# A change to a kernel

A Trainium2 kernel in raw Bass. Each change is traced through the code before it is run; then its result is given, and at the end why.

## The inputs

The reference program's inputs, by name, type and shape:

~~~text
x: float32 [32, 128, 128]
ctx_768: float32 [32, 128, 96]
mask_BxS2_bk0: bool [32, 128]
L0_attn_Wq: float32 [128, 128]
L0_attn_bq: float32 [128]
L0_attn_Wk: float32 [128, 128]
L0_attn_bk: float32 [128]
L0_attn_Wv: float32 [128, 128]
L0_attn_bv: float32 [128]
L0_attn_Wo: float32 [128, 128]
L0_attn_bo: float32 [128]
L0_xattn_Wq: float32 [128, 128]
L0_xattn_bq: float32 [128]
L0_xattn_Wk: float32 [96, 128]
L0_xattn_bk: float32 [128]
L0_xattn_Wv: float32 [96, 128]
L0_xattn_bv: float32 [128]
L0_xattn_Wo: float32 [128, 128]
L0_xattn_bo: float32 [128]
L0_ffn_router_w: float32 [128, 8]
L0_ffn_router_b: float32 [8]
L0_ffn_routed_w1: float32 [8, 128, 64]
L0_ffn_routed_w3: float32 [8, 128, 64]
L0_ffn_routed_w2: float32 [8, 64, 128]
L0_ffn_shared_w1: float32 [2, 128, 64]
L0_ffn_shared_w3: float32 [2, 128, 64]
L0_ffn_shared_w2: float32 [2, 64, 128]
L1_attn_W_attn: float32 [128, 384]
L1_attn_b_attn: float32 [384]
L1_attn_W_proj: float32 [128, 128]
L1_attn_b_proj: float32 [128]
L1_xattn_ln_x_g: float32 [96]
L1_xattn_ln_x_b: float32 [96]
L1_xattn_ln_l_g: float32 [128]
L1_xattn_ln_l_b: float32 [128]
L1_xattn_qn_g: float32 [64]
L1_xattn_kn_g: float32 [64]
L1_xattn_Wq: float32 [128, 128]
L1_xattn_Wkv: float32 [256, 96]
L1_xattn_Wlkv: float32 [256, 128]
L1_xattn_Wo: float32 [128, 128]
L1_xattn_bo: float32 [128]
L1_ffn_router_w: float32 [128, 8]
L1_ffn_router_b: float32 [8]
L1_ffn_w1: float32 [8, 128, 512]
L1_ffn_b1: float32 [8, 512]
L1_ffn_w2: float32 [8, 512, 128]
L1_ffn_b2: float32 [8, 128]
~~~

## The kernel

This version passes the check below. Parts that the changes do not touch are left out, as marked.

~~~python
from contextlib import ExitStack
import math
import numpy as np
import concourse.bass as bass
from concourse import mybir
F32, F32R, U8, I32 = mybir.dt.float32, mybir.dt.float32r, mybir.dt.uint8, mybir.dt.int32
ACT, ALU, AX = mybir.ActivationFunctionType, mybir.AluOpType, mybir.AxisListType
P = 128
B, D, DC = 32, 128, 96
H, DH = 16, 8
GB = 4
NG = B // GB
GT = GB * P
# ... lines 14 to 25 left out
ROW = P + 2
BLANKS = 4
NOWHERE = 1 << 20
AW = ["q", "q2", "k", "k2", "v", "o"]
ATT = {"self": 0, "cross": 1, "causal": 2}
N_WEIGHTS = 3 * len(AW) * P
COL_LATENT = 3 * 4
COL_V0 = COL_LATENT + 6
COL_RELU = COL_V0 + 1
# ... lines 35 to 42 left out
C_ID, C_ONES, C_MASK = 0, P, 5 * P
# ... lines 44 to 62 left out
def phase_semaphores(nc, ctx, phase, kind):
    numbers = sorted(nc.free_semaphores)[-2 * PHASE_SEMS:]
    own, other = (numbers[i * PHASE_SEMS:(i + 1) * PHASE_SEMS] for i in (phase % 2, 1 - phase % 2))
    free = iter(own)
    def sem(name):
        return ctx.enter_context(nc.semaphore(f"{kind}_{name}", num=next(free)))
    return sem, range(other[0], other[-1] + 1)
def batch_columns(tile, it, n):
    return tile[:, bass.ds(it * (8 * P) + n * P, P)]
def load_setup(nc, x, weights, cols, rows, consts, later, sb, sem, ready, routed):
    with ExitStack() as ctx:
        staged = ctx.enter_context(nc.sbuf_tensor("staged_consts", [P, N_CONST_R], F32))
        staged_w = ctx.enter_context(nc.sbuf_tensor("staged_weights", [P, N_WEIGHTS], F32))
        block = ctx.enter_context(nc.Block())
# ... lines 77 to 80 left out
        def _(sp):
            def load_group(sp, G, done):
                sp.dma_start(sb["x"][:, G * GT:(G + 1) * GT].rearrange("p (b d) -> p b d", d=D),
                             x[G * GB:(G + 1) * GB].rearrange("b p d -> p b d")).then_inc(done, 16)
            sp.dma_start(staged[:, :], consts[:, 0:N_CONST_R]).then_inc(consts_in, 16)
            load_group(sp, 0, x_in)
            sp.dma_start(staged_w[:, :], weights).then_inc(weights_in, 16)
            load_group(sp, 1, x_in)
            for G in range(2, NG):
                load_group(sp, G, ready["x"])
            for name, tile, src in later:
                sp.dma_start(sb[tile][:, :], src).then_inc(ready[name], 16)
            sp.wait_ge(blank_made, 2)
            sp.dma_start(routed.rearrange("(p n r) c -> p n (r c)", p=P, r=BLANKS),
                         sb["blank"][:, :, :].rearrange("p r c -> p (r c)").unsqueeze(1)
                         .broadcast_to([P, N_ROUTED // (P * BLANKS), BLANKS * ROW])).then_inc(ready["blank"], 16)
            sp.wait_ge(x_in, 32)
        @block.gpsimd
        def _(pool):
            pool.memset(sb["head_ones"][:, :, :], 0.0).then_inc(ones_zero, 1)
            pool.memset(sb["blank"][:, :, :], 0.0).then_inc(blank_made, 1)
            pool.wait_ge(blank_made, 1)
            pool.memset(sb["blank"][:, :, P].bitcast(I32), NOWHERE).then_inc(blank_made, 1)
            for m in sb["maxes"]:
                pool.memset(m[:, :], 0.0)
            for v in sb["v"]:
                pool.memset(v[:, :, :, :], 0.0)
            pool.wait_ge(ones_zero, 1)
            for j in range(U):
                pool.memset(sb["head_ones"][:, j, DH * j:DH * (j + 1)], 1.0)
        @block.scalar
        def _(act):
            act.dma_start(sb["const"][:, :], consts[:, N_CONST_R:N_CONST]).then_inc(rows_in, 16)
            act.dma_start(sb["cols"][:, :], cols).then_inc(rows_in, 16)
            act.dma_start(sb["rows"][:, :], rows).then_inc(rows_in, 16)
            w_out = weights.rearrange("p (a n c) -> p a n c", n=len(AW), c=P)[:, :, AW.index("o"), :]
            act.dma_start(sb["w_out"][:, :].rearrange("p (a c) -> p a c", c=P), w_out).then_inc(rows_in, 16)
            act.wait_ge(consts_in, 16)
            act.activation(sb["const_r"][:, :], staged[:, :], ACT.Copy)
            act.activation(sb["ident"][:, :], staged[:, C_ID:C_ID + P], ACT.Copy)
        @block.vector
        def _(dve):
# ... lines 123 to 126 left out
            for name in "qk":
# ... lines 128 to 130 left out
                bias, partner_bias = sb["cols"][:, c:c + 1], sb["cols"][:, c + 1:c + 2]
                dve.tensor_tensor(w, w, table(C_TURN, P), ALU.mult).then_inc(turned, 1)
                dve.tensor_tensor(partner, partner, table(C_TURN + P, P), ALU.mult).then_inc(turned, 1)
                dve.tensor_tensor(bias, bias, table(C_TURN_COL, 1), ALU.mult).then_inc(turned, 1)
# ... lines 135 to 138 left out
                dve.tensor_tensor(bias, bias, partner_bias, ALU.add).then_inc(turned, 1)
                made += 2
            dve.wait_ge(turned, made)
            dve.tensor_copy(sb["w_hi"][:, :], staged_w[:, :]).then_inc(split, 1)
            dve.tensor_copy(sb["rows_hi"][:, :], sb["rows"][:, 0:N_ROWS_R]).then_inc(split, 1)
            dve.wait_ge(split, 2)
            dve.tensor_tensor(sb["w_lo"][:, :], staged_w[:, :], sb["w_hi"][:, :].bitcast(F32), ALU.subtract)
            dve.tensor_tensor(sb["rows_lo"][:, :], sb["rows"][:, 0:N_ROWS_R], sb["rows_hi"][:, :].bitcast(F32), ALU.subtract)
ORDERS = {
    "self": {
        "PE": "T s0 f0 m y f1 q^5 s1 k^6 x^7 w k2^6 q2^5 v^4",
        "ACT": "ln^7 m e0 qh^3 xh^7 kh^5 e1",
        "DVE": "m0 a q^5 mo^10 k^6 m1 xl^7 n v^4 k2^6 q2^5",
# ... lines 152 to 160 stand in the diff
        "PE": "s0 k^5 T m y f0 s1 x^6 f1 w q^5 v^4",
        "ACT": "m kh^5 e0 xh^6 e1 k^6 q^5 ln^7 qh^4",
        "DVE": "m0 mo^8 a m1 xl^6 n v^4",
        "POOL": "rs^7 kl^3 q1 q0 km ql^2 bo^4",
    },
    "latent": {
        "PE": "K+2 C^8 T+0 m+0 w-1 f+0 y-2 X^9 s+1 P+5 o-1",
        "ACT": "v+3 sq+3 ax^8 e-1 ac^7 ln^10 oc-2 cp+4 kh+2",
        "DVE": "mc^12 ss+3 M+0 mx^14 d+2 hc^7 hx^8 sp+0 u+3 kl+2 n-1 a-2",
# ... lines 170 to 176 stand in the diff
    def kind(n):
        return kinds[n // B]
    def of_group(G):
        return kinds[G // NG]
    def weight(G, name, rows=P):
        c = (ATT[of_group(G)] * len(AW) + AW.index(name)) * P
        return sb["w_hi"][0:rows, c:c + P], sb["w_lo"][0:rows, c:c + P]
    def bias(G, name):
        c = ATT[of_group(G)] * 4 + AW.index(name)
        return sb["cols"][:, c:c + 1]
    def rows(G, at):
        c = at + ATT[of_group(G)] * P
        return sb["rows"][:, c:c + P]
# ... lines 190 to 196 left out
    def x_group(G, tile="x"):
        return sb[tile][:, G % NG * GT:(G % NG + 1) * GT]
    S, T = bank[:, 0:2 * GT], bank[:, 2 * GT:6 * GT]
    OM, PB = bank[:, 6 * GT:7 * GT], bank[:, 7 * GT:8 * GT]
    def s_bank(u):
        return S[:, (u % 2) * GT:(u % 2 + 1) * GT].rearrange("p (j k) -> p j k", j=U)
    def t_bank(u):
        return T[:, u * GT:(u + 1) * GT]
    AHEAD = {"T": 0, "f0": 0, "f1": 0, "y": -2, "s0": 2, "s1": 2, "m": 1, "w": -1, "e0": 0, "e1": 0, "x0": 0, "x1": 0,
             "m0": 2, "m1": 2, "n": -1, "a": -2, "mc": 1, "q0": 1, "q1": 1, "km2": 2, "km": 3}
    def steps(engine):
        for n in range(-10, NBT + 2):
# ... lines 209 to 219 stand in the diff
        number = {}
        for name, i in steps(engine):
            if name in names:
# ... lines 223 to 229 stand in the diff
    with ExitStack() as ctx:
        def buf(name, shape, dt=F32):
            return ctx.enter_context(nc.sbuf_tensor(f"{kinds[0]}_{name}", shape, dt))
        sem, used_before = phase_semaphores(nc, ctx, phase, kinds[0])
        stats, mean_var = buf("stats", [P, GB, 6]), buf("mean_var", [P, GB, 2])
        var_eps, rstd, power = buf("var_eps", [P, GB]), buf("rstd", [P, GB]), buf("power", [P, GB])
        shift_ln = buf("shift_ln", [P, GB])
        xn = buf("xn", [P, GB, D])
        x_hi, x_lo = buf("x_hi", [P, GT], F32R), buf("x_lo", [P, GT], F32R)
# ... lines 239 to 244 stand in the diff
        full = [buf(f"full{i}", [P, GT]) for i in range(2)]
        kq_hi = [[buf(f"kq_hi{i}{j}", [P, GT], F32R) for j in range(2)] for i in range(2)]
        kq_lo = [[buf(f"kq_lo{i}{j}", [P, GT], F32R) for j in range(2)] for i in range(2)]
# ... lines 248 to 260 left out
        pb_read = sem("pb_read")
        max_done, clipped = sem("max_done"), sem("clipped")
        recip_done, heads_done, x_kept = sem("recip_done"), sem("heads_done"), sem("x_kept")
        power_done, var_done, rstd_made, rstd_done = (sem("power_done"), sem("var_done"), sem("rstd_made"),
                                                      sem("rstd_done"))
# ... lines 266 to 271 stand in the diff
        def rows_of(u):
            return slice(32 * u, 32 * u + 32)
        def batch_cols(n):
            return slice((n % GB) * P, (n % GB + 1) * P)
        def parts_of(G):
            return max(rounded["kh", G], rounded["qh", G]), max(remainders["kl", G], remainders["ql", G])
        @block.tensor
        def _(pe):
            def split_matmul(out, l, r):
                pe.matmul(out, l[0], r[0], start=True, stop=False)
                pe.matmul(out, l[0], r[1], start=False, stop=False)
                return pe.matmul(out, l[1], r[0], start=False, stop=True)
# ... lines 284 to 293 left out
            def scores(n, pair):
                causal = kind(n) == "causal"
# ... lines 296 to 306 left out
            def key_scores(n):
                causal, clip = kind(n) == "causal", kind(n) == "cross"
# ... lines 309 to 349 left out
            def weigh(n):
# ... lines 351 to 353 left out
                pe.wait_ge(neg_max_done, min(n + 3, NBT))
                pe.wait_ge(pb_read, pb_uses["v", n // GB])
# ... lines 356 to 362 left out
            def bank_free(name, i):
                if pb_uses[name, i] > 1:
                    pe.wait_ge(pb_read, pb_uses[name, i] - 1)
# ... lines 366 to 383 left out
            def project(name, G):
                from_context = of_group(G) == "cross" and name != "q"
                bank_free(name, G)
                hi, lo = (c_hi, c_lo) if from_context else (x_hi, x_lo)
                w = weight(G, name, DC if from_context else P)
                if name == "v":
                    for b in range(GB):
                        cols = slice(b * P, (b + 1) * P)
                        mm = split_matmul(PB[:, cols], (hi[:, cols], lo[:, cols]), w)
# ... lines 393 to 400 stand in the diff
                elif step == "y":
                    out_project(i)
                elif step in ("s0", "s1"):
# ... lines 404 to 415 left out
        def _(act):
            def exps(n, pair):
# ... lines 418 to 420 left out
                act.activation(probs[n % 2][:, 2 * pair:2 * pair + 2, :, :].rearrange("p u j q -> p (u j q)"),
                               T[:, 2 * pair * GT:(2 * pair + 2) * GT], ACT.Exp, scale=scale).then_inc(exp_done, 1)
            def copy_neg_max(n):
# ... lines 424 to 426 left out
                act.activation(neg_max[n % 2][:, :], OM, ACT.Copy).then_inc(neg_max_done, 1)
            def full_free(engine, G, i):
                if G > 0:
                    engine.wait_ge(hi_done, rounded[("kh", "qh")[i], G - 1])
                    engine.wait_ge(lo_done, remainders[("kl", "ql")[i], G - 1])
            def evict(name, G):
# ... lines 433 to 435 left out
                act.activation(full[i][:, :], PB, ACT.Identity, bias=bias(G, name)).then_inc(pb_read, 1)
            def hi_of(G, i):
# ... lines 438 to 441 left out
                else:
                    act.wait_ge(pb_read, pb_uses["kq"[i], G])
                act.activation(kq_hi[i][G % 2][:, :], full[i][:, :], ACT.Copy).then_inc(hi_done, 1)
            def layernorm(G):
# ... lines 446 to 448 left out
                for b in range(GB):
                    op = act.activation(xn[:, b, :], x_of(GB * G + b), ACT.Identity,
                                        scale=rstd[:, b:b + 1], bias=shift_ln[:, b:b + 1])
                op.then_inc(xn_done, 1)
            def round_inputs(G):
                act.wait_ge(x_transposed, G + 1)
                act.activation(x_hi[:, :], PB, ACT.Copy).then_inc(x_hi_done, 1)
# ... lines 456 to 463 stand in the diff
                elif step in ("k", "q"):
                    evict(step, i)
                elif step in ("kh", "qh"):
                    hi_of(i, "kq".index(step[0]))
                elif step == "xh":
                    round_inputs(i)
                elif step == "ch":
# ... lines 471 to 474 left out
        def _(dve):
            def head_max(n, pair):
# ... lines 477 to 480 left out
                dve.tensor_reduce(out.rearrange("p j u -> p u j"), S.rearrange("p (u j k) -> p u j k", u=2, j=U),
                                  AX.X, ALU.max, negate=True).then_inc(max_done, 1)
            def clip_scores(n, pair):
                dve.wait_ge(keyed, 2 * (n - B0) + pair + 1)
                t = T[:, 2 * pair * GT:(2 * pair + 2) * GT]
                dve.tensor_scalar(t, t, CLAMP / scale, -CLAMP / scale, ALU.min, ALU.max).then_inc(clipped, 1)
# ... lines 487 to 493 left out
            def rotate(name, G):
# ... lines 495 to 499 left out
                dve.scalar_tensor_tensor(dst[:, :, :], PB.rearrange("p (b t) -> p b t", t=P), bias(G, name),
                                         (sin if second else cos).unsqueeze(1).broadcast_to([P, GB, P]),
                                         ALU.add, ALU.mult).then_inc(pb_read, 1)
            def values(G):
# ... lines 504 to 511 left out
                op.then_inc(pb_read, 1)
            def moments(G):
                if of_group(G) == "self" and G >= 2:
                    dve.wait_ge(x_ready, 16 * (NG - 2))
                if G >= NG:
                    dve.wait_ge(pb_read, pb_uses["y", GB * (G - NG) + GB - 1])
# ... lines 518 to 526 left out
            def input_lo(G):
                dve.wait_ge(x_hi_done, G + 1)
                dve.tensor_tensor(x_lo[:, :], PB, x_hi[:, :].bitcast(F32), ALU.subtract).then_inc(pb_read, 1)
# ... lines 530 to 536 stand in the diff
                dve.wait_ge(lo_done, remainders[("kl", "ql")[i], G])
                c = 2 * (G % NG) + i
                dve.tensor_reduce(sb["lo_sums"][:, c:c + 1], kq_lo[i][G % 2][:, :].bitcast(F32),
                                  AX.X, ALU.add).then_inc(lo_summed, 1)
            def add_output(n):
# ... lines 542 to 549 stand in the diff
                elif step == "n":
                    normalise(i)
                elif step == "a":
# ... lines 553 to 568 left out
        def _(pool):
# ... lines 570 to 582 left out
            def add_bias(G):
                pool.wait_ge(xn_done, G + 1)
                if of_group(G) == "cross":
                    pool.wait_ge(x_kept, 16 * (G - G0 + 1))
                x = x_group(G)
                pool.tensor_tensor(x, x, rows(G, 0).unsqueeze(1).broadcast_to([P, GB, P]), ALU.add).then_inc(biased, 1)
            def turned(G, i):
                last = max(pb_uses["kq"[i], G], pb_uses[("k2", "q2")[i], G])
                pool.wait_ge(pb_read, last)
                if G > 0:
                    pool.wait_ge(hi_done, rounded[("kh", "qh")[i], G - 1])
# ... lines 594 to 596 left out
            def lo_of(G, i):
                pool.wait_ge(hi_done, rounded[("kh", "qh")[i], G])
                if G > 1:
                    pool.wait_ge(shifted, 2 * (GB * G - GB))
                    if of_group(G - 2) == "cross":
                        pool.wait_ge(lo_summed, sums[("ks", "qs")[i], G - 2])
                pool.tensor_tensor(kq_lo[i][G % 2][:, :], full[i][:, :], kq_hi[i][G % 2][:, :].bitcast(F32),
                                   ALU.subtract).then_inc(lo_done, 1)
            def mask(n, out, src, done):
                pool.tensor_tensor(out[n % 2][:, :, :],
                                   src[(n // GB) % 2][:, batch_cols(n)].bitcast(F32).unsqueeze(1).broadcast_to([P, U, P]),
                                   slots.unsqueeze(2).broadcast_to([P, U, P]), ALU.mult).then_inc(done, 1)
# ... lines 609 to 621 left out
            def clip_max(n):
                pool.wait_ge(max_done, 2 * n + 2)
                pool.sem_inc(passed, 1)
# ... lines 625 to 632 stand in the diff
                elif step in ("q0", "q1"):
                    mask_queries(i, int(step[1]))
                elif step in ("kt", "qt"):
                    turned(i, "kq".index(step[0]))
                elif step in ("km2", "km"):
                    mask_keys(i)
                elif step in ("kl", "ql"):
                    lo_of(i, "kq".index(step[0]))
                elif step == "rs":
# ... lines 642 to 647 stand in the diff
                for G in range(NG):
                    if G0:
                        sp.wait_ge(pb_read, pb_uses["y", B0 - B + GB * G + GB - 1])
                    sp.dma_start(x_group(G, "x_before"), x_group(G)).then_inc(x_kept, 16)
                    if G > 0:
# ... lines 653 to 730 stand in the diff
    H1, H3, GATE, YT, TR, LG = ps[0:2], ps[2:4], ps[4], ps[5], ps[6], ps[7]
    cr = sb["const_r"]
    table = lambda c, n: sb["const"][:, c - N_CONST_R:c - N_CONST_R + n]
    first_wins = table(C_DESCEND, E0).unsqueeze(1).broadcast_to([P, GB, E0])
    router_b = sb["rows"][:, R_ROUTER0:R_ROUTER0 + E0]
    WU = 2 * NB * P
    NH = 3
    with ExitStack() as ctx:
        def buf(name, shape, dt=F32):
            return ctx.enter_context(nc.sbuf_tensor(f"ffn0_{name}", shape, dt))
        sem, used_before = phase_semaphores(nc, ctx, phase, "ffn0")
        raw = sb["raw_ffn0"]
        w_hi, w_lo = buf("w_hi", [P, WU + E0], F32R), buf("w_lo", [P, WU + E0], F32R)
# ... lines 744 to 751 left out
        top, first = buf("top", [P, 2, GB]), buf("first", [P, GB])
# ... lines 753 to 765 left out
        y_summed, y_back = sem("y_summed"), sem("y_back")
        x_hi_done, x_lo_done, e_done, g_done = sem("x_hi_done"), sem("x_lo_done"), sem("e_done"), sem("g_done")
        silu_done, gate_copied, y_copied = sem("silu_done"), sem("gate_copied"), sem("y_copied")
# ... lines 769 to 787 stand in the diff
            return hidden[k % 2] if k < NB - 1 else hidden[2]
        @block.tensor
        def _(pe):
            def split_matmul(out, l, r, start=True, stop=True):
                pe.matmul(out, l[0], r[0], start=start, stop=False)
                pe.matmul(out, l[0], r[1], start=False, stop=False)
                return pe.matmul(out, l[1], r[0], start=False, stop=stop)
            def weight(c, width=P):
                return w_hi[:, c:c + width], w_lo[:, c:c + width]
            def xs(n, cols=slice(0, GT)):
                return x_hi[n % 2][:, cols], x_lo[n % 2][:, cols]
            def up(it, n, k):
# ... lines 800 to 804 left out
                split_matmul(H1[i % 2][:, :], weight(k * P), xs(n)).then_inc(h1_made, 1)
                if i - 1 > 0:
                    pe.wait_ge(product_done, it * (2 * NB) + (i - 1))
                split_matmul(H3[i % 2][:, :], weight((NB + k) * P), xs(n)).then_inc(h3_made, 1)
# ... lines 809 to 854 left out
            def slot(it, n):
                if there(it, n + 1) and not there(it, n):
                    transpose_x(it, n + 1)
                for k in range(NB):
                    if there(it, n):
                        up(it, n, k)
                        if k < NB - 1:
                            spread_gate(it, n, k)
                    if k == 0 and there(it, n) and there(it, n + 1):
                        transpose_x(it, n + 1)
                    if k >= 2 and there(it, n):
                        down(it, n, k - 2)
                    elif k < 2 and there(it, n - 1):
                        down(it, n - 1, NB + k - 2)
                    if k == 1 and there(it, n + 1):
                        make_logits(it, n + 1)
                    if k == 3 and there(it, n - 1):
                        transpose_back(it, n - 1)
                    if k == NB - 1 and there(it, n + 1):
                        transpose_gates(it, n + 1)
# ... lines 875 to 877 left out
        def _(act):
# ... lines 879 to 892 left out
            def normalise(it, G):
# ... lines 894 to 896 left out
                for b in range(GB):
                    op = act.activation(xn[:, b, :], columns(it, G, b, P), ACT.Identity, bias=shift_ln[:, b:b + 1],
                                        scale=rstd[:, b:b + 1])
                op.then_inc(xn_done, 1)
            def slot(it, n):
                for k in range(NB):
                    if k == 0 and not there(it, n) and there(it, n + 1):
                        input_hi(it, n + 1)
                    if there(it, n):
                        make_silu(it, n, k)
                        if k < NB - 1:
                            copy_gate(it, n, k)
                    if k == 0 and there(it, n) and there(it, n + 1):
                        input_hi(it, n + 1)
                    if k == 1 and there(it, n - 1):
                        act.wait_ge(y_summed, it * (2 * NB) + (NB * n))
                        if n - 1 > 0:
                            act.wait_ge(y_back, it * 2 + (n - 1))
                        copy(y[:, :], YT[:, :], y_copied)
                    if k == 3 and there(it, n + 2):
                        normalise(it, n + 2)
                    if k == NB - 1 and there(it, n + 1):
                        act.wait_ge(g_transposed, it * 2 + (n + 2))
                        if n - 1 >= 0:
                            act.wait_ge(gate_spread, it * (2 * NB - 2) + ((NB - 1) * n))
                        copy(g_parts[(n + 1) % 2][:, :], LG[0:2 * E0, :], g_done)
# ... lines 923 to 932 left out
        def _(dve):
# ... lines 934 to 949 left out
            def route(it, n, steps):
                base = RS * n
                for s in steps:
# ... lines 953 to 958 left out
                    if base + s > 0:
                        dve.wait_ge(routed, it * (2 * RS) + (base + s))
# ... lines 961 to 986 left out
                    elif s == 16:
                        op = dve.tensor_tensor(shares[:, :, :, :], one_hot[:, :, :, :],
                                               two[:, :, :].unsqueeze(3).broadcast_to([P, 2, GB, E0]), ALU.mult)
# ... lines 990 to 992 left out
                        op = dve.tensor_copy(gate_parts[:, :, 0:E0], gates[:, :, :])
                    else:
# ... lines 995 to 1001 stand in the diff
                    dve.wait_ge(shift_done, it * 2 + G)
                for b in range(GB):
                    dve.bn_stats(stats[:, b, :], columns(it, G, b, P)).then_inc(stats_done, 1)
# ... lines 1005 to 1014 left out
            def input_lo(it, n):
                dve.wait_ge(x_hi_done, it * 2 + (n + 1))
                dve.tensor_tensor(x_lo[n % 2][:, :], TR[:, :], x_hi[n % 2][:, :].bitcast(F32), ALU.subtract)\
                    .then_inc(x_lo_done, 1)
            def slot(it, n):
                for k in range(NB):
                    if k == 0 and not there(it, n) and there(it, n + 1):
                        input_lo(it, n + 1)
                    if there(it, n):
                        make_product(it, n, k)
# ... lines 1025 to 1030 stand in the diff
                    if k == 2 and there(it, n + 1):
                        route(it, n + 1, range(7, 13))
                    if k == 2 and there(it, n + 2):
                        shift(it, n + 2)
                    if k == 3 and there(it, n + 1):
                        route(it, n + 1, range(13, RS))
                    if k == NB - 1 and there(it, n - 1):
                        dve.wait_ge(y_back, it * 2 + n)
                        dve.wait_ge(xn_done, it * 2 + n)
                        x = columns(it, n - 1)
                        dve.tensor_tensor(x, TR[:, :], x, ALU.add).then_inc(x_added, 1)
            dve.wait_ge(split, 2)
            dve.tensor_tensor(w_lo[:, 0:WU], raw[:, 0:WU], w_hi[:, 0:WU].bitcast(F32), ALU.subtract)
            dve.tensor_tensor(w_lo[:, WU:], raw[:, 3 * NB * P:], w_hi[:, WU:].bitcast(F32), ALU.subtract).then_inc(split_lo, 1)
            run(dve, slot)
        @block.gpsimd
        def _(pool):
# ... lines 1048 to 1067 left out
            def second_exp(it, n):
                pool.wait_ge(routed, it * (2 * RS) + (RS * n + 13))
# ... lines 1070 to 1072 left out
            def slot(it, n):
                for k in range(NB):
                    if k >= 1 and there(it, n):
                        gate_hidden(it, n, k - 1)
                    if k == 1 and there(it, n + 2):
                        reciprocal_deviation(it, n + 2)
                    if k == 2 and there(it, n + 1):
                        second_exp(it, n + 1)
            pool.sem_clear(used_before)
# ... lines 1082 to 1085 left out
def relu_experts(nc, phase, sb, ps, ready, w, routed, returned, out):
    X = sb["x"]
# ... lines 1088 to 1091 left out
    PB = 2 * GB
# ... lines 1093 to 1102 left out
    NX, NY, NW = 8, 4, 4
    with ExitStack() as ctx:
        def buf(name, shape, dt=F32):
            return ctx.enter_context(nc.sbuf_tensor(f"relu_{name}", shape, dt))
        sem, used_before = phase_semaphores(nc, ctx, phase, "relu")
# ... lines 1108 to 1111 left out
        rows = [buf(f"rows{i}", [P, 2, GB, ROW]) for i in range(4)]
        x_t = [buf(f"x_t{i}", [P, GT]) for i in range(2)]
        logits, rest, match = buf("logits", [P, PB, E1]), buf("rest", [P, PB, E1]), buf("match", [P, PB, E1])
        top, first = buf("top", [P, 2, PB]), buf("first", [P, PB])
# ... lines 1116 to 1118 left out
        base, ranked, chosen = buf("base", [P, E1]), buf("ranked", [P, PB, E1]), buf("chosen", [P, 2, PB, E1])
        place = buf("place", [P, 2, PB])
        place_i = [buf(f"place_i{i}", [P, 2, PB], I32) for i in range(2)]
        count, fill = buf("count", [P, E1]), buf("fill", [P, E1, E1])
# ... lines 1123 to 1131 left out
        w_hi = [buf(f"w_hi{i}", [P, F1], F32R) for i in range(2)]
        w_lo = [buf(f"w_lo{i}", [P, F1], F32R) for i in range(2)]
# ... lines 1134 to 1147 left out
        y_summed, y_t_done, y_back, y_done = sem("y_summed"), sem("y_t_done"), sem("y_back"), sem("y_done")
        y_sent = [sem(f"y_sent{i}") for i in range(NY)]
# ... lines 1150 to 1154 left out
        block = ctx.enter_context(nc.Block())
        @block.tensor
        def _(pe):
# ... lines 1158 to 1566 left out
def latent_attention(nc, phase, sb, ps, t, ready):
    kc, HL, DL = DC, 2, D // 2
    X = sb["x"]
    TR, PL, PC, KT, S, T, O, M = ps
    cr, cols = sb["const_r"], sb["cols"]
    ident, ident_r = sb["ident"][:, :], cr[:, C_ID:C_ID + P]
# ... lines 1573 to 1587 left out
    def count(engine, names):
        number = {}
        for name, i in steps(engine):
            if name in names:
                number[name, i] = len(number) + 1
        return number
    m_uses, tr_uses = count("PE", ("m", "o", "y")), count("PE", ("X", "C"))
    rounded, remainders = count("DVE", ("hx", "hc")), count("POOL", ("lx", "lc"))
    with ExitStack() as ctx:
        def buf(name, shape, dt=F32):
            return ctx.enter_context(nc.sbuf_tensor(f"latent_{name}", shape, dt))
        sem, used_before = phase_semaphores(nc, ctx, phase, "latent")
        raw = sb["raw_xattn1"]
        w_hi, w_lo = buf("w_hi", [P, 5 * P], F32R), buf("w_lo", [P, 5 * P], F32R)
        wo = raw[:, 5 * P:6 * P]
# ... lines 1603 to 1646 left out
        block = ctx.enter_context(nc.Block())
# ... lines 1648 to 1656 left out
            def split_matmul(out, l, r, start=True, stop=True):
                pe.matmul(out, l[0], r[0], start=start, stop=False)
                pe.matmul(out, l[0], r[1], start=False, stop=False)
                return pe.matmul(out, l[1], r[0], start=False, stop=stop)
# ... lines 1661 to 1738 left out
            for step, i in steps("PE"):
# ... lines 1740 to 1745 left out
        def _(act):
# ... lines 1747 to 1790 left out
            def normalise_inputs(G):
# ... lines 1792 to 1794 left out
                for b in range(GB):
                    op = act.activation(xn[:, b, :], x_of(GB * G + b), ACT.Identity, scale=rstd[:, GB + b:GB + b + 1],
                                        bias=shift_ln[:, b:b + 1])
# ... lines 1798 to 1805 left out
            act.activation(mask_rows[:, :], sb["mask_by_row"][:, :], ACT.Identity, scale=-MASKED,
                           bias=masked[:, :]).then_inc(masks_made, 1)
# ... lines 1808 to 1814 left out
        def _(dve):
# ... lines 1816 to 1894 left out
            def key_lo(n):
# ... lines 1896 to 1908 left out
            for step, i in steps("DVE"):
# ... lines 1910 to 1915 left out
        def _(pool):
# ... lines 1917 to 1948 left out
            def query_lo(n):
# ... lines 1950 to 1952 left out
                pool.tensor_tensor(q_lo[n % 4][:, :], q_heads[:, :, :].rearrange("p h q -> p (h q)"),
                                   q_hi[n % 4][:, :].bitcast(F32), ALU.subtract).then_inc(q_lo_done, 1)
# ... lines 1955 to 1960 left out
            def add_bias(G):
                pool.wait_ge(x_normal, G + 1)
                x = X[:, G * GT:(G + 1) * GT]
                pool.tensor_tensor(x, x, bo.unsqueeze(1).broadcast_to([P, GB, P]), ALU.add).then_inc(biased, 1)
            pool.sem_clear(used_before)
# ... lines 1966 to 1978 left out
        def _(sp):
            for G in range(NG):
                if G > 0:
                    sp.wait_ge(c_normal, G)
                sp.dma_start(ctx_in[:, :, :], t["ctx_768"][G * GB:(G + 1) * GB, :, :].rearrange("b p d -> p b d"))\
                    .then_inc(ctx_loaded, 16)
def decoder(nc, t, out):
    with ExitStack() as ctx:
        def buf(name, shape, dt=F32):
            return ctx.enter_context(nc.sbuf_tensor(name, shape, dt))
        def sem(name):
            return ctx.enter_context(nc.semaphore(name))
        sb = {
            "x": buf("x_all", [P, B * D]),
            "const_r": buf("const_r", [P, N_CONST_R], F32R),
            "ident": buf("ident", [P, P]),
            "const": buf("const", [P, N_CONST - N_CONST_R]),
            "cols": buf("cols", [P, N_COLS]),
# ... lines 1997 to 2001 left out
        sb["mask_by_col"] = buf("mask_by_col", [P, B], U8)
        sb["raw_xattn1"] = buf("raw_xattn1", [P, W_LATENT])
        bank = ctx.enter_context(nc.psum_tensor("bank", [P, 8 * GT], F32))[:, :]
# ... lines 2005 to 2010 stand in the diff
            def buf(name, shape, dt=F32):
                return early.enter_context(nc.sbuf_tensor(name, shape, dt))
            sb.update({
                "w_hi": buf("w_hi", [P, N_WEIGHTS], F32R),
                "w_lo": buf("w_lo", [P, N_WEIGHTS], F32R),
# ... lines 2016 to 2021 left out
            load_setup(nc, t["x"], t["weights"], t["cols"], t["rows"], t["consts"],
                       [("ffn0", "raw_ffn0", t["w_ffn0"]), ("xattn1", "raw_xattn1", t["w_xattn1"]),
                        ("xattn1", "mask_by_row", t["mask_by_row"]), ("xattn1", "mask_by_col", t["mask_by_col"])],
                       sb, sem, ready, routed)
            with ExitStack() as kept:
# ... lines 2027 to 2038 stand in the diff
    c[:, C_ID:C_ID + P] = eye
    for u in range(U):
# ... lines 2041 to 2060 left out
    for n, table in enumerate((hidden.T, hidden)):
        for half in range(2):
            rows = table[half * P // 2:(half + 1) * P // 2]
# ... lines 2064 to 2067 left out
    ch = np.arange(D)
# ... lines 2069 to 2078 left out
def packed(i):
    ch = np.arange(D)
# ... lines 2081 to 2084 left out
    wq, wk, wv, wo = (i["L0_attn_" + n].T for n in ("Wq", "Wk", "Wv", "Wo"))
    bq, bk = i["L0_attn_bq"], i["L0_attn_bk"]
    w = [wq, wq[:, half], wk, wk[:, half], wv, wo]
    cols = [bq, bq[half], bk, bk[half]]
# ... lines 2089 to 2104 left out
    rows = bo + [xa["bo"]] + bv + [i["L0_ffn_router_b"], i["L1_ffn_router_b"]]
# ... lines 2106 to 2109 left out
    w_ffn1 = np.concatenate([i["L1_ffn_w1"], i["L1_ffn_w2"].reshape(E1, C1, P, D).transpose(0, 2, 1, 3).reshape(E1, P, F1)],
# ... lines 2111 to 2140 left out
~~~

## The check

Each version is built for the chip and then run in the instruction-level simulator with its race detector on. The run must end, and the outputs must be finite and agree with the reference within bounds. A version can fail by a data race, a semaphore race, a deadlock, NaN or inf, wrong values, a read of memory that it has not written, or a refusal by the build. The simulator fills memory that was never written with NaN and refuses most reads of bytes that still belong to an earlier tile.

## Change 1, to the kernel above

~~~diff
--- before.py
+++ after.py
@@ -152,9 +152,9 @@
         "POOL": "qt^3 bo^6 rs^8 kl^2 km2 kt^4 q1 ql^2 q0",
     },
     "cross": {
-        "PE": "T s0 k^3 m y x^4 f0 w q^3 f1 s1 c^4 v^3",
-        "ACT": "m xh^4 kh^3 e0 q^3 qh^3 e1 ch^4 ln^5 k^4",
-        "DVE": "cs^3 cl^3 x0 mo^7 a x1 m0 xl^4 n m1 qs^1 ks^2 v^3",
+        "PE": "T s0 k^3 m y x^4 f0 w q^3 f1 s1 c^4 v^3 gv!6 gy!5 gb!3",
+        "ACT": "m xh^4 kh^3 e0 q^3 qh^3 e1 ch^4 ln^5 k^4 gv!6",
+        "DVE": "cs^3 cl^3 x0 mo^7 a x1 m0 xl^4 n m1 qs^1 ks^2 v^3 gk!6 gl!5 gy!4 gz!4 gb!2",
         "POOL": "kl^1 ql^1 mc q1 q0 km bo^2 rs^5",
     },
     "causal": {
@@ -170,7 +170,7 @@
         "POOL": "cn^8 rs^11 ql+1 bo^8 iv+3 lx^7 lc^7",
     },
 }
-def attention(nc, phase, kinds, sb, bank, context=None, x_ready=None):
+def attention(nc, phase, kinds, sb, bank, context=None, x_ready=None, uniform=None):
     NBT, NGT = len(kinds) * B, len(kinds) * NG
     scale = float(DH) ** -0.5
     KEY, QUERY = 0, 1
@@ -209,11 +209,17 @@
             found = []
             for number, k in enumerate(kinds):
                 order = ORDERS[k][engine].split()
+                whole = sum("!" not in step for step in order)
                 for place, step in enumerate(order):
+                    if "!" in step:
+                        name, _, left = step.partition("!")
+                        if n == NBT - int(left):
+                            found.append((1 + place, number, name, 0))
+                        continue
                     name, _, lead = step.partition("^")
                     first = n + int(lead) if lead else n + AHEAD[name]
                     if first // B == number and not (lead and first % GB):
-                        found.append((place / len(order), number, name, first // GB if lead else first))
+                        found.append((place / whole, number, name, first // GB if lead else first))
             for _, _, name, i in sorted(found):
                 yield name, i
     def count(engine, names):
@@ -223,7 +229,7 @@
                 number[name, i] = len(number) + 1
         return number
     PIECES = ("k", "k2", "q", "q2", "v")
-    pb_uses = count("PE", ("y", "x", "c") + PIECES)
+    pb_uses = count("PE", ("y", "x", "c", "gv", "gy", "gb") + PIECES)
     projections = count("PE", PIECES)
     rounded, remainders = count("ACT", ("kh", "qh")), count("POOL", ("kl", "ql"))
     turns, sums = count("POOL", ("kt", "qt")), count("DVE", ("ks", "qs"))
@@ -239,6 +245,11 @@
         if "cross" in kinds:
             ctx_in = buf("ctx_in", [P, GB, DC])
             c_hi, c_lo = buf("c_hi", [DC, GT], F32R), buf("c_lo", [DC, GT], F32R)
+            key_hi, key_lo = buf("key_hi", [DC, B], F32R), buf("key_lo", [DC, B], F32R)
+            v_mean, v_hi, v_lo = buf("v_mean", [P, B]), buf("v_hi", [P, B], F32R), buf("v_lo", [P, B], F32R)
+            zeros, bad, found = buf("zeros", [P, 2 * NG]), buf("bad", [P, 1]), buf("found", [P, 1])
+            ones, y_mean = buf("ones", [P, P]), buf("y_mean", [B, D])
+            y_rows = [buf(f"y_rows{i}", [P, GT]) for i in range(2)]
         if "self" in kinds:
             by_cos = [buf(f"by_cos{i}", [P, GB, P]) for i in range(2)]
             by_sin = [buf(f"by_sin{i}", [P, GB, P]) for i in range(2)]
@@ -266,6 +277,12 @@
         full_done, lo_done, k_masked, q_masked = sem("full_done"), sem("lo_done"), sem("k_masked"), sem("q_masked")
         max_clipped, biased, lo_summed = sem("max_clipped"), sem("biased"), sem("lo_summed")
         ctx_loaded = sem("ctx_loaded")
+        keys_summed, keys_split, mean_made, mean_split = (sem("keys_summed"), sem("keys_split"), sem("mean_made"),
+                                                          sem("mean_split"))
+        y_made, y_sent, kept_done = sem("y_made"), sem("y_sent"), sem("kept_done")
+        y_back = [sem(f"y_back{i}") for i in range(2)]
+        ones_set, bad_summed, bad_spread, found_done = (sem("ones_set"), sem("bad_summed"), sem("bad_spread"),
+                                                        sem("found_done"))
         block = ctx.enter_context(nc.Block())
         B0 = kinds.index("cross") * B if "cross" in kinds else NBT
         G0 = B0 // GB
@@ -393,8 +410,23 @@
                 else:
                     mm = split_matmul(PB, w, (hi[:, :], lo[:, :]))
                 mm.then_inc(projected, 1)
+            def mean_of_values():
+                pe.wait_ge(keys_split, 2)
+                bank_free("gv", 0)
+                split_matmul(PB[:, 0:B], weight(NGT - 1, "v", DC), (key_hi[:, :], key_lo[:, :])).then_inc(mean_made, 1)
+            def mean_output():
+                pe.wait_ge(mean_split, 3)
+                bank_free("gy", 0)
+                split_matmul(PB[0:B, 0:D], (v_hi[:, :], v_lo[:, :]), weight(NGT - 1, "o")).then_inc(y_made, 1)
+            def spread_bad():
+                pe.wait_ge(bad_summed, 2)
+                pe.wait_ge(ones_set, 1)
+                bank_free("gb", 0)
+                pe.matmul(PB[:, 0:1], ones[:, :], bad[:, :], start=True, stop=True).then_inc(bad_spread, 1)
             for step, i in steps("PE"):
-                if step == "T":
+                if step[0] == "g":
+                    {"gv": mean_of_values, "gy": mean_output, "gb": spread_bad}[step]()
+                elif step == "T":
                     key_scores(i)
                 elif step in ("f0", "f1"):
                     shift(i, int(step[1]))
@@ -456,8 +488,16 @@
             def round_context(G):
                 act.wait_ge(c_transposed, G - G0 + 1)
                 act.activation(c_hi[:, :], PB[0:DC, :], ACT.Copy).then_inc(c_hi_done, 1)
+            def keep_mean():
+                act.wait_ge(mean_made, 1)
+                act.activation(v_mean[:, :], PB[:, 0:B], ACT.Identity, scale=1.0 / P,
+                               bias=sb["cols"][:, COL_V0:COL_V0 + 1]).then_inc(pb_read, 1)
+                act.wait_ge(pb_read, pb_uses["gv", 0])
+                act.activation(v_hi[:, :], v_mean[:, :], ACT.Copy).then_inc(mean_split, 2)
             for step, i in steps("ACT"):
-                if step in ("e0", "e1"):
+                if step == "gv":
+                    keep_mean()
+                elif step in ("e0", "e1"):
                     exps(i, int(step[1]))
                 elif step == "m":
                     copy_neg_max(i)
@@ -530,7 +570,7 @@
             def context_sums(G):
                 dve.wait_ge(c_hi_done, G - G0 + 1)
                 dve.tensor_reduce(sb["key_sums"][:, G % NG * GB:(G % NG + 1) * GB],
-                                  PB[0:DC, :].rearrange("p (b k) -> p b k", k=P), AX.X, ALU.add)
+                                  PB[0:DC, :].rearrange("p (b k) -> p b k", k=P), AX.X, ALU.add).then_inc(keys_summed, 1)
             def context_lo(G):
                 dve.tensor_tensor(c_lo[:, :], PB[0:DC, :], c_hi[:, :].bitcast(F32), ALU.subtract).then_inc(pb_read, 1)
             def sum_lo(G, i):
@@ -542,8 +582,32 @@
                 dve.wait_ge(out_projected, n + 1)
                 dve.wait_ge(biased, n // GB + 1)
                 dve.tensor_tensor(x_of(n), PB[:, 0:P], x_of(n), ALU.add).then_inc(pb_read, 1)
+            def split_keys():
+                dve.wait_ge(keys_summed, NG)
+                dve.tensor_copy(key_hi[:, :], sb["key_sums"][:, :]).then_inc(keys_split, 1)
+                dve.wait_ge(keys_split, 1)
+                dve.tensor_tensor(key_lo[:, :], sb["key_sums"][:, :], key_hi[:, :].bitcast(F32), ALU.subtract)\
+                    .then_inc(keys_split, 1)
+            def mean_lo():
+                dve.wait_ge(mean_split, 2)
+                dve.tensor_tensor(v_lo[:, :], v_mean[:, :], v_hi[:, :].bitcast(F32), ALU.subtract).then_inc(mean_split, 1)
+            def keep_output():
+                dve.wait_ge(y_made, 1)
+                dve.tensor_tensor(y_mean[:, :], PB[0:B, 0:D], rows(NGT - 1, 0)[0:B, :], ALU.add).then_inc(pb_read, 1)
+            def find_bad():
+                dve.wait_ge(lo_summed, 2 * NG)
+                dve.tensor_scalar(zeros[:, :], sb["lo_sums"][:, :], 0.0, None, ALU.mult).then_inc(bad_summed, 1)
+                dve.wait_ge(bad_summed, 1)
+                dve.tensor_reduce(bad[:, :], zeros[:, :], AX.X, ALU.add).then_inc(bad_summed, 1)
+            def set_flag():
+                dve.wait_ge(bad_spread, 1)
+                dve.tensor_copy(found[:, :], PB[:, 0:1]).then_inc(pb_read, 1)
+                dve.wait_ge(pb_read, pb_uses["gb", 0])
+                dve.tensor_tensor(sb["flag"][:, :], found[:, :], found[:, :], ALU.not_equal)
             for step, i in steps("DVE"):
-                if step in ("x0", "x1"):
+                if step[0] == "g":
+                    {"gk": split_keys, "gl": mean_lo, "gy": keep_output, "gz": find_bad, "gb": set_flag}[step]()
+                elif step in ("x0", "x1"):
                     clip_scores(i, int(step[1]))
                 elif step in ("m0", "m1"):
                     head_max(i, int(step[1]))
@@ -625,8 +689,15 @@
                 m = maxes[n % 2][:, :].rearrange("p (j s) -> p j s", s=P + 1)[:, :, 0:P:32]
                 pool.tensor_scalar(m, m, CLAMP / scale, -CLAMP / scale, ALU.min, ALU.max).then_inc(max_clipped, 1)
             pool.sem_clear(used_before)
+            def add_mean(G):
+                pool.wait_ge(y_back[G % 2], 16 * (G // 2 + 1))
+                pool.wait_ge(x_kept, 16 * NG)
+                x = sb["x_before"][:, G * GT:(G + 1) * GT]
+                pool.tensor_tensor(x, x, y_rows[G % 2][:, :], ALU.add).then_inc(kept_done, 1)
             pool.memset(power[:, :], -0.5).then_inc(power_done, 1)
             pool.wait_ge(power_done, 1)
+            if "cross" in kinds:
+                pool.memset(ones[:, :], 1.0).then_inc(ones_set, 1)
             for step, i in steps("POOL"):
                 if step == "mc":
                     clip_max(i)
@@ -642,6 +713,9 @@
                     reciprocal_deviation(i)
                 elif step == "bo":
                     add_bias(i)
+            if "cross" in kinds:
+                for G in range(NG):
+                    add_mean(G)
         if "cross" in kinds:
             @block.sync
             def _(sp):
@@ -653,78 +727,14 @@
                         sp.wait_ge(c_transposed, G)
                     sp.dma_start(ctx_in[:, :, :], context[G * GB:(G + 1) * GB, :, :].rearrange("b p d -> p b d"))\
                         .then_inc(ctx_loaded, 16)
-def uniform_guard(nc, phase, sb, ps):
-    a = ATT["cross"]
-    wv, wo = (slice((a * len(AW) + AW.index(n)) * P, (a * len(AW) + AW.index(n) + 1) * P) for n in "vo")
-    with ExitStack() as ctx:
-        def buf(name, shape, dt=F32):
-            return ctx.enter_context(nc.sbuf_tensor(f"guard_{name}", shape, dt))
-        sem, used_before = phase_semaphores(nc, ctx, phase, "guard")
-        key_hi, key_lo = buf("key_hi", [DC, B], F32R), buf("key_lo", [DC, B], F32R)
-        zeros, bad, ones, flag = buf("zeros", [P, 2 * NG]), buf("bad", [P, 1]), buf("ones", [P, P]), ps[0][:, 256:257].bitcast(I32)
-        found = buf("found", [P, 1])
-        v_mean, v_hi, v_lo = buf("v_mean", [P, B]), buf("v_hi", [P, B], F32R), buf("v_lo", [P, B], F32R)
-        y = buf("y", [B, D])
-        steps, ones_set, means_made, mean_copied = sem("steps"), sem("ones_set"), sem("means_made"), sem("mean_copied")
-        y_made, y_spread, y_added = sem("y_made"), sem("y_spread"), sem("y_added")
-        block = ctx.enter_context(nc.Block())
-        @block.gpsimd
-        def _(pool):
-            pool.sem_clear(used_before)
-            pool.memset(ones[:, :], 1.0).then_inc(ones_set, 1)
-        @block.vector
-        def _(dve):
-            dve.tensor_copy(key_hi[:, :], sb["key_sums"][:, :]).then_inc(steps, 1)
-            dve.tensor_scalar(zeros[:, :], sb["lo_sums"][:, :], 0.0, None, ALU.mult).then_inc(steps, 1)
-            dve.wait_ge(steps, 2)
-            dve.tensor_tensor(key_lo[:, :], sb["key_sums"][:, :], key_hi[:, :].bitcast(F32), ALU.subtract)\
-                .then_inc(steps, 1)
-            dve.tensor_reduce(bad[:, :], zeros[:, :], AX.X, ALU.add).then_inc(steps, 1)
-            dve.wait_ge(means_made, 1)
-            dve.tensor_copy(found[:, :], ps[1][:, 0:1]).then_inc(steps, 1)
-            dve.wait_ge(mean_copied, 2)
-            dve.tensor_tensor(v_lo[:, :], v_mean[:, :], v_hi[:, :].bitcast(F32), ALU.subtract).then_inc(steps, 1)
-            dve.wait_ge(steps, 6)
-            dve.tensor_tensor(flag[:, :], found[:, :], found[:, :], ALU.not_equal).then_inc(steps, 1)
-            dve.wait_ge(y_made, 1)
-            dve.tensor_tensor(y[:, :], ps[2][0:B, 0:D], sb["rows"][0:B, a * P:(a + 1) * P], ALU.add)\
-                .then_inc(steps, 1)
-            for g in range(NG):
-                dve.wait_ge(y_spread, g + 1)
-                cols = slice(g * GT, (g + 1) * GT)
-                dve.tensor_tensor(sb["x_before"][:, cols], ps[1 + g % 7][:, :], sb["x_before"][:, cols], ALU.add)\
-                    .then_inc(y_added, 1)
-            dve.wait_ge(steps, 8)
-            dve.wait_ge(y_added, NG)
-            dve.copy_predicated(sb["x"][:, :], flag.broadcast_to([P, B * D]), sb["x_before"][:, :])
-        @block.tensor
-        def _(pe):
-            def split_matmul(out, l, r):
-                pe.matmul(out, l[0], r[0], start=True, stop=False)
-                pe.matmul(out, l[0], r[1], start=False, stop=False)
-                return pe.matmul(out, l[1], r[0], start=False, stop=True)
-            pe.wait_ge(ones_set, 1)
-            pe.wait_ge(steps, 4)
-            split_matmul(ps[0][:, 0:B], (sb["w_hi"][0:DC, wv], sb["w_lo"][0:DC, wv]), (key_hi[:, :], key_lo[:, :]))
-            pe.matmul(ps[1][:, 0:1], ones[:, :], bad[:, :], start=True, stop=True).then_inc(means_made, 1)
-            pe.wait_ge(steps, 6)
-            split_matmul(ps[2][0:B, 0:D], (v_hi[:, :], v_lo[:, :]), (sb["w_hi"][:, wo], sb["w_lo"][:, wo]))\
-                .then_inc(y_made, 1)
-            pe.wait_ge(steps, 8)
-            for b in range(B):
-                if b == 7 * GB:
-                    pe.wait_ge(y_added, 1)
-                mm = pe.matmul(ps[1 + (b // GB) % 7][:, (b % GB) * P:(b % GB + 1) * P],
-                               sb["ident"][0:B, b:b + 1].broadcast_to([B, P]), y[:, :], start=True, stop=True)
-                if b % GB == GB - 1:
-                    mm.then_inc(y_spread, 1)
-        @block.scalar
-        def _(act):
-            act.wait_ge(means_made, 1)
-            act.activation(v_mean[:, :], ps[0][:, 0:B], ACT.Identity, scale=1.0 / P,
-                           bias=sb["cols"][:, COL_V0:COL_V0 + 1]).then_inc(mean_copied, 1)
-            act.wait_ge(mean_copied, 1)
-            act.activation(v_hi[:, :], v_mean[:, :], ACT.Copy).then_inc(mean_copied, 1)
+                sp.wait_ge(pb_read, pb_uses["gy", 0])
+                sp.dma_start(uniform, y_mean[:, :]).then_inc(y_sent, 16)
+                sp.wait_ge(y_sent, 16)
+                for G in range(NG):
+                    if G > 1:
+                        sp.wait_ge(kept_done, G - 1)
+                    sp.dma_start(y_rows[G % 2][:, :], uniform[G * GB:(G + 1) * GB, :].rearrange("b d -> (b d)").unsqueeze(0)
+                                 .broadcast_to([P, GT])).then_inc(y_back[G % 2], 16)
 def gated_experts(nc, phase, sb, ps, ready):
     NB = E0 // 2 + 1
     X = sb["x"]
@@ -769,19 +779,15 @@
         stats_done, mean_done, shift_done, xn_done = sem("stats_done"), sem("mean_done"), sem("shift_done"), sem("xn_done")
         routed, x_added = sem("routed"), sem("x_added")
         product_done, gated, shared_done = sem("product_done"), sem("gated"), sem("shared_done")
+        chosen = sem("chosen")
         constants, var_done, rstd_done, passed = sem("constants"), sem("var_done"), sem("rstd_done"), sem("passed")
         RS = 20
         block = ctx.enter_context(nc.Block())
         def run(engine, slot):
-            for n in range(-2, 2):
-                slot(0, n)
-            with engine.Fori(0, 2) as it:
-                for n in range(2, 4):
-                    slot(it, n)
-            for n in range(6, NG + 1):
+            for n in range(-2, NG + 1):
                 slot(0, n)
         def there(it, G):
-            return not isinstance(it, int) or 0 <= G < NG
+            return 0 <= G < NG
         def columns(it, G, b=0, width=GT):
             return X[:, bass.ds(it * (2 * GT) + G * GT + b * P, width)]
         def hidden_of(n, k):
@@ -995,7 +1001,11 @@
                         op = dve.tensor_tensor(gate_parts[:, :, E0:2 * E0], gates[:, :, :],
                                                gate_parts[:, :, 0:E0].bitcast(F32), ALU.subtract)
                     op.then_inc(routed, 1)
+            def choose(it, G):
+                dve.copy_predicated(columns(it, G), sb["flag"][:, :].broadcast_to([P, GT]),
+                                    sb["x_before"][:, bass.ds(it * (2 * GT) + G * GT, GT)]).then_inc(chosen, 1)
             def moments(it, G):
+                dve.wait_ge(chosen, it * 2 + (G + 1))
                 if G > 0:
                     dve.wait_ge(mean_done, it * (2 * GB) + (GB * G))
                     dve.wait_ge(rstd_done, it * 2 + G)
@@ -1025,6 +1035,7 @@
                     if k == 0 and there(it, n) and there(it, n + 1):
                         input_lo(it, n + 1)
                     if k == 0 and there(it, n + 2):
+                        choose(it, n + 2)
                         moments(it, n + 2)
                     if k == 1 and there(it, n + 1):
                         route(it, n + 1, range(0, 7))
@@ -2005,6 +2016,7 @@
         ps = [bank[:, i * GT:(i + 1) * GT] for i in range(8)]
         ready = {name: sem(f"{name}_weights_in") for name in ("x", "blank", "ffn0", "xattn1")}
         routed = nc.dram_tensor("routed", (N_ROUTED, ROW), F32, kind="Internal").ap()
+        uniform = nc.dram_tensor("uniform", (B, D), F32, kind="Internal").ap()
         returned = nc.dram_tensor("returned", (2 * B * P, D), F32, kind="Internal").ap()
         sb["blank"] = buf("blank", [P, BLANKS, ROW])
         with ExitStack() as early:
@@ -2027,12 +2039,12 @@
                 sb["x_before"] = kept.enter_context(nc.sbuf_tensor("x_before", [P, B * D], F32))
                 sb["key_sums"] = kept.enter_context(nc.sbuf_tensor("key_sums", [DC, B], F32))
                 sb["lo_sums"] = kept.enter_context(nc.sbuf_tensor("lo_sums", [P, 2 * NG], F32))
-                attention(nc, 0, ("self", "cross"), sb, bank, t["ctx_768"], ready["x"])
-                uniform_guard(nc, 1, sb, ps)
-            gated_experts(nc, 2, sb, ps, ready)
-            attention(nc, 3, ("causal",), sb, bank)
-        latent_attention(nc, 4, sb, ps, t, ready)
-        relu_experts(nc, 5, sb, ps, ready, t["w_ffn1"], routed, returned, out)
+                sb["flag"] = kept.enter_context(nc.sbuf_tensor("flag", [P, 1], I32))
+                attention(nc, 0, ("self", "cross"), sb, bank, t["ctx_768"], ready["x"], uniform)
+                gated_experts(nc, 1, sb, ps, ready)
+            attention(nc, 2, ("causal",), sb, bank)
+        latent_attention(nc, 3, sb, ps, t, ready)
+        relu_experts(nc, 4, sb, ps, ready, t["w_ffn1"], routed, returned, out)
 def shape_constants():
     c = np.zeros((P, N_CONST), np.float32)
     eye = np.eye(P, dtype=np.float32)
~~~

### Trace

1. Hunks in diff order.
 - ORDERS["cross"] gains `gv!6 gy!5 gb!3` on PE, `gv!6` on ACT and `gk!6 gl!5 gy!4 gz!4 gb!2` on DVE.
 - `steps` parses `!`, placing such a step at `n == NBT - left` with key `1 + place`. `whole` excludes these steps.
 - `pb_uses` counts gv, gy and gb.
 - attention gains SBUF buffers (key_hi to y_rows) and 13 semaphores.
 - PE gains three matmul functions writing PB. ACT gains keep_mean.
 - `context_sums` now increments keys_summed. DVE gains five functions.
 - Pool gains the `ones` memset and a trailing add_mean loop over y_rows and x_before.
 - SP sends y_mean to DRAM `uniform` and broadcasts it back.
 - uniform_guard is removed.
 - gated_experts unrolls its loop, adds `chosen`, and calls `choose` before `moments`.
 - decoder adds `uniform` and `sb["flag"]`, and renumbers the phases 0 to 4.

2. Schedule arithmetic. kinds = ("self","cross"), B = 32, so NBT = 64, NG = 8, NGT = 16, B0 = 32, G0 = 8. Ordinary keys are `place / whole` < 1, and `!` keys are at least 1, so a `!` step runs after every ordinary step of its n. PE: gv ends n=58, gy ends n=59, gb ends n=61. ACT: gv ends n=58. DVE: gk ends n=58, gl ends n=59, gy then gz end n=60, gb ends n=62. Dividing by `whole` leaves the old fractions unchanged, so the old order is preserved.

3. Neighbours in PB. A `^` step runs at n = 4G − lead. The last group, G = 15, gives x and c at n=56, and k, q and v at n=57. From n=58 on, the only other PB user is `y`. `AHEAD["y"]` is -2, so y(i) runs at n = i+2: y56 at 58, y57 at 59, y58 at 60, y59 at 61, y60 at 62. DVE's `a` has the same -2, so a58 is at n=60 and a60 at n=62. The PB order on PE is y56, gv, y57, gy, y58, y59, gb, y60 and so on.

4. gk and gv. `dve.wait_ge(keys_summed, NG)` needs 8 increments. `context_sums` runs for G = 8..15, the last at DVE n=57, so the count is met. keys_split reaches 1, the second op waits for it, then it reaches 2. PE's `pe.wait_ge(keys_split, 2)` is therefore met, provided DVE can finish its n=58. There a56 needs y56, and m0 and m1 of 60 need s0 and s1 of 60. All of these precede gv in PE's n=58. No cycle appears.

5. keep_mean on ACT. It waits mean_made 1, reads PB[:,0:32] and increments pb_read. It then waits `pb_uses["gv", 0]` before reading v_mean back. PB uses are serial, so only that increment reaches the value. The ACT step sits at the end of n=58, the same place as PE's gv, so y57's PB can be released. The copy does `.then_inc(mean_split, 2)`. The Trainium skill (its main page) lists compute semaphores as incrementing by 1, and no printed line shows the builder refusing 2. This remains a doubt.

6. gl and gy on PE. gl at the end of DVE n=59 waits mean_split 2 and raises it to 3. At n=59 DVE first needs a57, hence y57, which PE issues in n=59 before gy. PE's gy at the end of n=59 waits mean_split 3 and `bank_free("gy", 0)`, which is the read of y57 by a57. Both are met. PB[0:32,0:128] is written and y_made becomes 1.

7. Who reads gy's result, and when? `keep_output` is the only reader: `dve.wait_ge(y_made, 1)`, then a tensor_tensor on PB that increments pb_read. It is DVE's `gy!4`, at the end of n=60. After gl, DVE must first run its ordinary n=60 steps in listed order: x0, a, x1, m0, n, m1 (those in range).
 - a58 contains `dve.wait_ge(out_projected, n + 1)`, a wait for 59. Only out_project(58) supplies it, and that is PE's y58 at n=60.
 - y58 follows gy in PB. The gate is `pe.wait_ge(pb_read, pb_uses[name, i] - 1)`, and `pb_uses["y",58] - 1` equals `pb_uses["gy",0]`.
 - That count is reached only after keep_output's increment, which DVE issues after a58.
 - So PE waits for DVE's gy, while DVE, held at a58, waits for PE's y58.

8. Does y58 really carry the gate? The body of `out_project` is left out. `add_output` reads `PB[:, 0:P]`, so y writes PB, and `bank_free` is written for every pb_uses name, y included. If y were ungated, it would overwrite PB columns 0..127 that gy left and keep_output had not read. That would put wrong values into `y_mean`. Gated or not, the printed lines as they stand do not make the step clean.

9. Could another order release it? Engine queues take instructions in program order. The older cross-iteration case differs: PE's c^4 ends n=4G−4, and its readers `cs^3 cl^3` head DVE's list at n=4G−3, ahead of `a`. `v^3` is last on both PE and DVE at the same n. Only the new `gy!4` puts a read after the `a` of the following n. Nothing else reads gy's PB or raises pb_read in between.

10. gb has the same shape. PE gb ends n=61 and DVE gb ends n=62. DVE's a60 comes first at n=62 and waits for y60, which waits for gb's PB to be read by set_flag. A second cycle exists, met later.

11. SP and Pool tail. SP waits `pb_uses["gy", 0]`, sends y_mean, waits y_sent 16, then fills y_rows with kept_done G−1 guarding reuse. For G=2 that is kept_done ≥ 1, add_mean(0) done. For G=7 it is 6, add_mean(5) done. y_back has one semaphore per slot: 16, 32, 48, 64. add_mean also waits x_kept 128 before touching x_before. Its own order is sound, though it would never be reached.

12. gated_experts. At n=-2, choose(0) raises chosen to 1 and moments(0) waits 1. At the last trip, n=5, G=7, it waits 8 after the eighth increment. `flag` is now SBUF [P,1] I32, written by set_flag before the copy reads it in the next block, and starts at partition 0 like x_before. The unrolled slots n = -2..8 repeat the former loop's indices with it = 0. Phase numbers still alternate in parity. PHASE_SEMS is left out, so the fit of 13 more semaphores is open.

13. Weighing. The cycle of step 7 holds on every schedule, because it rests on PE and DVE program order and on the single pb_read count. The gb cycle comes behind it. The increment by 2 and the semaphore count would be build matters, but no printed line makes them fail. The forecast is a hang near n=60 of the cross phase, PE at y58 and DVE at a58.

Verdict before the run: it deadlocks (chance of passing: 6 in 100).

### Result

The version deadlocked.

~~~text
DeadlockException: Deadlock detected!
simulate(): machine quiescent with 9 timeline(s) still parked — deadlock:
  Core 0: PE waits for DVE, DVE waits for PE.
  Core 0: PE is stuck at I-5063 (Matmult, kernel.py:387): self_pb_read (Sem154) is 147 and must be >= 148. DVE I-7609 (TensorTensor, kernel.py:584) would add 1, but comes 1 instruction after I-7608, where DVE is stuck; 7 more instructions would add to it.
  Core 0: DVE is stuck at I-7608 (EventSemaphore, just before kernel.py:584): self_out_projected (Sem144) is 58 and must be >= 59. PE I-5063 (Matmult, kernel.py:387) would add 1, but PE is stuck at it; 5 more instructions would add to it.
  Core 0: ACT is stuck at I-6203 (EventSemaphore, just before kernel.py:453): self_shifted (Sem141) is 120 and must be >= 121. PE I-5067 (Matmult, kernel.py:352) would add 1, but comes 3 instructions after I-5063, where PE is stuck; 7 more instructions would add to it.
  Core 0: PL is stuck at I-8701 (EventSemaphore, just before kernel.py:690): self_max_done (Sem155) is 124 and must be >= 126. DVE I-7614 (TensorReduce, kernel.py:521) would add 1, but comes 4 instructions after I-7608, where DVE is stuck; 3 more instructions would add to it.
  Core 0: SP is stuck at I-8776 (DMACopy, kernel.py:731): self_pb_read (Sem154) is 147 and must be >= 148. DVE I-7609 (TensorTensor, kernel.py:584) would add 1, but comes 1 instruction after I-7608, where DVE is stuck; 7 more instructions would add to it.
~~~

## Trying a fix

Steps 7 and 10 found this: PE's Matmult of y58 needs pb_read 148, which DVE's `gy` supplies, but DVE stands one instruction earlier, at a58 for out_projected 59. Each DVE reader, `gy` and `gb`, must stand in its PE writer's trip, as `v^3` does.

~~~diff
--- before.py
+++ after.py
@@ -155,5 +155,5 @@
         "PE": "T s0 k^3 m y x^4 f0 w q^3 f1 s1 c^4 v^3 gv!6 gy!5 gb!3",
         "ACT": "m xh^4 kh^3 e0 q^3 qh^3 e1 ch^4 ln^5 k^4 gv!6",
-        "DVE": "cs^3 cl^3 x0 mo^7 a x1 m0 xl^4 n m1 qs^1 ks^2 v^3 gk!6 gl!5 gy!4 gz!4 gb!2",
+        "DVE": "cs^3 cl^3 x0 mo^7 a x1 m0 xl^4 n m1 qs^1 ks^2 v^3 gk!6 gl!5 gy!5 gz!4 gb!3",
         "POOL": "kl^1 ql^1 mc q1 q0 km bo^2 rs^5",
     },
~~~

DVE now reads gy's result after gl in n=59 and gb's in n=61, before a58 and a60, so both cycles open; gz in n=60 still precedes PE's gb. The risk is that DVE ends those trips waiting for PE's end of the same trip, but `v^3` already does so. The SP and Pool tail and the unrolled expert phase have not yet run and may hide a second fault; their printed counts agree, so passing is likely. Chance of passing: 82 in 100.

The patched version passed the check.

The run confirms that both readers can end their writers' trips, n=59 and n=61, and that the tails of SP and Pool and the unrolled expert phase finish; the patched version was not run on a chip. The patch cures the fault and keeps the whole change. DVE gives up its chance to start the next trip's steps before those reads. Moving `gy` alone was not run, so the need to move `gb` as well rests on step 10's order. One place in the try is wrong: the instruction right behind DVE's wait, I-7609 at line 584, is a58's own add, while `gy`'s read comes later, behind the other steps of n=60. Its "must" is also too strict: a reader may stand in the next trip if it comes ahead of `a`, as `cs^3` does, but a `!` step always ends its trip.

## Why change 1 failed

The message shows the deciding rule: an engine held at a wait issues nothing behind it. The Trainium skill's hang page names an unsatisfiable set of waits as a cause of hangs, and its TensorE page keeps matmuls in program order and VectorE strict FIFO, so a chip would hang too (not run). Before the change, `uniform_guard` did this work in its own block, without `pb_read` and outside the order of `y` and `a`.

The trace in hindsight. The forecast was right, and step 7 decided it with the exact pair, y58 and a58. Where step 7 says that the count "is reached only after keep_output's increment", and step 9 that nothing else raises `pb_read` in between, both overlook a58's own add. It raises `pb_read` too, and on DVE it comes before keep_output; the message names it as I-7609. It stands behind the same wait, so the circle is the same. Step 8 rested on the left-out body of `out_project`; the message confirms the gate, with PE held on `self_pb_read`. Step 9 is false where it says "Only the new `gy!4` puts a read after the `a` of the following n". `gb!2` does so too, as step 10 itself finds. That second circle was never reached, and the patched version has `gb!3`. The doubts of steps 5 and 12, `.then_inc(mean_split, 2)` and the room for 13 more semaphores, did not stop the build or the simulator, since both stand in the patched version; that settles nothing about the chip.

To carry over. When a new step shares a buffer whose next writer waits for the last read, check that the step's reader comes, in the reading engine's program order, before any wait that only the buffer's next use can satisfy.
